# A change to a kernel

A Trainium2 kernel in raw Bass. Each change is traced through the code before it is run; then its result is given, and at the end why.

## The inputs

From the reference program:

~~~python
kernel_name = 'mk_gps_d2_gnn_r8_21a7ee'
~~~

The reference program's inputs, by name, type and shape:

~~~text
x: float32 [1250, 512]
src: int32 [20000]
dst: int32 [20000]
edge_attr_8: float32 [20000, 8]
L0_gnn_ln_g: float32 [512]
L0_gnn_ln_b: float32 [512]
L0_gnn_Wq: float32 [512, 512]
L0_gnn_bq: float32 [512]
L0_gnn_Wk: float32 [512, 512]
L0_gnn_bk: float32 [512]
L0_gnn_Wv: float32 [512, 512]
L0_gnn_bv: float32 [512]
L0_gnn_W1: float32 [512, 512]
L0_gnn_b1: float32 [512]
L0_gnn_W2: float32 [512, 512]
L0_gnn_b2: float32 [512]
L0_mix_Wqkv: float32 [1536, 512]
L0_mix_Wout: float32 [512, 512]
L0_mix_bout: float32 [512]
L0_ffn_Wg: float32 [512, 8]
L0_ffn_bg: float32 [8]
L0_ffn_W1: float32 [8, 512, 256]
L0_ffn_b1: float32 [8, 256]
L0_ffn_W2: float32 [8, 256, 512]
L0_ffn_b2: float32 [8, 512]
L1_gnn_W1l: float32 [512, 512]
L1_gnn_b1l: float32 [512]
L1_gnn_W1r: float32 [512, 512]
L1_gnn_W2l: float32 [512, 512]
L1_gnn_b2l: float32 [512]
L1_gnn_W2r: float32 [512, 512]
L1_gnn_ln1_w: float32 [512]
L1_gnn_ln1_b: float32 [512]
L1_gnn_ln2_w: float32 [512]
L1_gnn_ln2_b: float32 [512]
L1_mix_Wq: float32 [512, 512]
L1_mix_Wk: float32 [512, 512]
L1_mix_Wv: float32 [512, 512]
L1_mix_Wo: float32 [512, 512]
L1_mix_bo: float32 [512]
L1_mix_proj: float32 [266, 64]
L1_ffn_Wg: float32 [512, 16]
L1_ffn_bg: float32 [16]
L1_ffn_We: float32 [16, 512, 512]
L1_ffn_be: float32 [16, 512]
~~~

## The kernel

This version passes the check below. Parts that the changes do not touch are left out, as marked.

~~~python
from collections import namedtuple
from contextlib import ExitStack
import concourse.bass as bass
from concourse import mybir
import numpy as np
P = 128
N = 1250
D = 512
E = 20000
H = 8
HD = D // H
NT = 10
NP = NT * P
# ... lines 14 to 16 left out
CH = [(0, 512), (512, 512), (1024, 256)]
# ... lines 18 to 20 left out
TILES = 166
# ... lines 22 to 25 left out
M = 266
# ... lines 27 to 37 left out
I32 = mybir.dt.int32
# ... lines 39 to 62 left out
    return c, np.broadcast_to(np.arange(NP, dtype=np.float16), (P, NP)).copy()
class Build:
# ... lines 65 to 67 left out
    def over(self, name, new, shape, dt=F32, words=0):
        return self.nc.alloc_sbuf_tensor_at(f"s{self.stage}_{new}", shape, dt, offset=self.where[name] + 4 * words)
    def tools(self, ctx, sems):
        nc = self.nc
        self.stage = n = self.stage + 1
        def sb(name, shape, dt=F32):
            self.where[name] = -(-nc.sbuf_base // 32) * 32
            return ctx.enter_context(nc.sbuf_tensor(f"s{n}_{name}", shape, dt))
        ps = lambda name, shape, dt=F32: ctx.enter_context(nc.psum_tensor(f"s{n}_{name}", shape, dt))
        self.held = held = []
        ctx.callback(self.clear, held)
        s = namedtuple("Semaphores", sems)(*[self.semaphore(f"{n}_{self.stage}") for n in sems.split()])
        return sb, ps, s
# ... lines 81 to 84 left out
    def semaphore(self, name):
        self.held.append(self.nc.alloc_semaphore(name))
        return self.held[-1]
def chain(eng, sem):
    n = [0]
    def link(ins):
        n[0] += 1
        ins.then_inc(sem, 1)
        eng.wait_ge(sem, n[0])
# ... lines 94 to 124 left out
def chunks(w, c0=0, cw=D):
    return [w[:, c, c0:c0 + cw] for c in range(w.shape[1])]
# ... lines 127 to 181 left out
def prepare(b, top):
    nc, a = b.nc, b.a
    psb, _, _ = b.tools(top, "")
    b.cst = psb("cst", [P, 1056 + BITS])
    b.iota_h = psb("iota_h", [P, NP], F16)
    b.starts = psb("starts", [1, 16], I32)
    b.steps = psb("steps", [1, TILES // BITS + 1], I32)
    b.cols = psb("cols", [P, 28])
    b.deg = psb("deg", [P, NT])
    b.few = psb("few", [1, 1], I32)
    b.R0 = psb("R0", [P, NT, D])
    b.xnT = psb("xnT", [P, KC, NP])
    b.rs = psb("rs", [P, NT])
    b.q_dram = nc.dram_tensor("q_dram", (NP, D), F32).ap()
    b.k_dram = nc.dram_tensor("k_dram", (NP, D), F32).ap()
    b.v_dram = nc.dram_tensor("v_dram", (NP, D), F32).ap()
# ... lines 198 to 200 left out
    b.sort = top.enter_context(ExitStack())
    psb, _, so = b.tools(b.sort, "scattered")
    b.scattered = so.scattered
    psb("xg_reg", [P, KC * NP])
    b.xgT = xgT = b.over("xg_reg", "xgT", [P, KC, NP])
    b.rec = rec = psb("rec", [EP, ET, RW])
    b.rowid = rowid = psb("rowid", [EP, ET], I32)
    b.ids_i = ids_i = psb("ids_i", [EP, 2, ET], I32)
    with ExitStack() as ctx:
        sb, ps, s = b.tools(ctx, "cst_in iota_in x_in ids_in ew_in gb_in zeroed stats roots root2 scaled xn tp tp_free onehot "
                                "chain_v counted offs_ps based pairs mm mm_free ids rec_ready pad_ready zero_in "
                                "pad_out kv_sb consts lnb")
        w_in = [b.semaphore(f"w_in{i}") for i in range(2)]
        kv_out = [b.semaphore(f"kv_out{i}") for i in range(4)]
# ... lines 215 to 233 left out
        before = sb("before", [EP, EP], BF16)
        picks = [sb(f"pick{i}", [EP, 3, WB]) for i in range(2)]
        hilo = b.over("pick0", "hilo", [EP, 2, ET], I32)
        off = sb("off", [HI, 4])
        off_i = sb("off_i", [HI, 2], I32)
        place_f = sb("place_f", [EP, 12])
        pos = sb("pos", [EP, 3, 12], I32)
        bank = [ps(f"bank{i}", [P, D]) for i in range(8)]
# ... lines 242 to 250 left out
        block = ctx.enter_context(nc.Block())
        @block.sync
        def _(sp):
# ... lines 254 to 267 left out
            sp.dma_start(b.iota_h[:, :], a["c_iota"]).then_inc(s.iota_in, 16)
# ... lines 269 to 280 left out
        def _(pool):
# ... lines 282 to 291 left out
            for t in range(SORTED_EARLY):
                if t % 12 == 0:
                    pool.wait_ge(s.ids, t // 12 + 1)
                nc.gpsimd.indirect_dma_start(
                    out=b.rec_dram, out_offset=bass.IndirectOffsetOnAxis(ap=rowid[:, t:t + 1], axis=0),
                    in_=rec[:, t, :], in_offset=None).then_inc(b.scattered, 16)
# ... lines 298 to 330 left out
        def _(dve):
# ... lines 332 to 339 left out
            for part in range(4):
                t = slice(part * QT, (part + 1) * QT)
                v.tensor_tensor(oh[:EP, t, 0:HI], hilo[:, 0, t].unsqueeze(2).broadcast_to([EP, QT, HI]),
                                cst[:EP, 256:256 + HI].unsqueeze(1).broadcast_to([EP, QT, HI]), ALU.is_equal)
                v.tensor_tensor(oh[:EP, t, HI:], hilo[:, 1, t].unsqueeze(2).broadcast_to([EP, QT, LO]),
                                cst[:EP, 256 + HI:256 + HI + LO].unsqueeze(1).broadcast_to([EP, QT, LO]),
                                ALU.is_equal).then_inc(s.onehot, 1)
# ... lines 347 to 381 left out
            v.tensor_copy(rec[:, :, 2].bitcast(I32), ids_i[:, 1, :])
# ... lines 383 to 387 left out
            def place(g):
                t0 = 12 * g
                nt = sum(k for _, k in GROUPS[g])
                for t, k in GROUPS[g]:
# ... lines 392 to 395 left out
                    v.scalar_tensor_tensor(out=pick[:, 0:k, 0:EP], in0=src[:, :, 0:EP], scalar=1.5,
                                           in1=before[:, :].unsqueeze(1).broadcast_to([EP, k, EP]), op0=ALU.is_ge, op1=ALU.mult)
                    v.tensor_tensor(pick[:, 0:k, EP:WB].rearrange("p t (i l) -> p t i l", i=2),
                                    src[:, :, EP:WB].rearrange("p t (i l) -> p t i l", i=2),
                                    oh[:EP, t:t + k, HI:].unsqueeze(2).broadcast_to([EP, k, 2, LO]), ALU.mult).then_inc(s.mm_free, 1)
# ... lines 401 to 431 left out
            v.tensor_copy(lnb[:, :, :], b.cols[:, KC:2 * KC].unsqueeze(2).broadcast_to([P, KC, P])).then_inc(s.lnb, 1)
# ... lines 433 to 508 left out
def linear_attention(b, top):
    nc, a, cst = b.nc, b.a, b.cst
    ident = cst[:, 0:128]
    with ExitStack() as ctx:
        sb, ps, s = b.tools(ctx, "fa fa_free fd fd_free kmax kexp qsub qexp qn v_in krow qT_in ctx_in cv ca "
                                "dst_oh dst_ps dst_sb deg_out deg_in degmax q_in")
        w_in = [b.semaphore(f"mw_in{i}") for i in range(3)]
# ... lines 516 to 531 left out
        hilo = sb("hilo", [EP, 2, ET], I32)
# ... lines 533 to 535 left out
        WORDS = TILES // BITS + 1
# ... lines 537 to 541 left out
        bank = [ps(f"bank{i}", [P, D]) for i in range(8)]
        block = ctx.enter_context(nc.Block())
# ... lines 544 to 560 left out
        def _(pool):
            for t in range(SORTED_EARLY, ET):
                nc.gpsimd.indirect_dma_start(
                    out=b.rec_dram, out_offset=bass.IndirectOffsetOnAxis(ap=b.rowid[:, t:t + 1], axis=0),
                    in_=b.rec[:, t, :], in_offset=None).then_inc(b.scattered, 16)
            pool.wait_ge(b.scattered, 16 * ET)
        @block.tensor
        def _(pe):
# ... lines 569 to 588 left out
            for m in range(KC):
                for c0, cw in CH:
                    dst = fill_a()
                    for c in range(KC):
                        last = nc.tensor.matmul(dst[:, 0:cw], w[1][:, c, m * P:(m + 1) * P], b.xnT[:, c, c0:c0 + cw],
# ... lines 594 to 596 left out
            for t, k in THREES:
                last = nc.tensor.matmul(bank[7][:k * HB, 0:k * LB], oh_hi[:EP, t * HB:(t + k) * HB],
                                        oh_lo[:EP, t:t + k, :], start=(t == 0), stop=(k < 3), skip_group_check=True)
# ... lines 600 to 619 left out
            pe.wait_ge(s.v_in, NT)
# ... lines 621 to 628 left out
            for m in range(KC):
                pe.wait_ge(s.ctx_in, m + 1)
                for c0, cw in CH:
                    dst = fill_a()
                    nc.tensor.matmul(dst[:, 0:cw], cx[:, m, :], qT[:, m, c0:c0 + cw], start=True, stop=True).then_inc(s.fa, 1)
# ... lines 634 to 636 left out
        def _(act):
# ... lines 638 to 646 left out
            for m in range(KC):
                for c0, cw in CH:
                    empty(kT[:, m, c0:c0 + cw], cw, None)
# ... lines 650 to 658 left out
            act.sem_inc(s.v_in, NT)
# ... lines 660 to 669 left out
            for m in range(KC):
                for c0, cw in CH:
                    empty(b.xnT[:, m, c0:c0 + cw], cw, None)
            act.wait_ge(s.fa_free, n[0])
        @block.vector
        def _(dve):
# ... lines 676 to 679 left out
            link(nc.vector.tensor_tensor(step[:, :, :], b.iota_h[0:1, 0:WORDS * BITS].unsqueeze(2).broadcast_to([1, WORDS * BITS, NT - 1]),
                                         begin[:, :].unsqueeze(1).broadcast_to([1, WORDS * BITS, NT - 1]), ALU.is_equal))
            link(nc.vector.tensor_reduce(steps[:, 0:WORDS * BITS], step[:, :, :], AX.X, ALU.add))
            by_word = steps[:, 0:WORDS * BITS].rearrange("p (w i) -> p w i", w=WORDS)
            link(nc.vector.tensor_tensor(by_word, by_word, cst[0:1, 1056:1056 + BITS].unsqueeze(1).broadcast_to([1, WORDS, BITS]), ALU.mult))
            link(nc.vector.tensor_reduce(steps[:, WORDS * BITS:], by_word, AX.X, ALU.add))
            nc.vector.tensor_copy(b.steps[:, :], steps[:, WORDS * BITS:])
            nc.vector.tensor_tensor(oh_hi[:EP, :].rearrange("p (t h) -> p t h", h=HB), hilo[:, 0, :].unsqueeze(2).broadcast_to([EP, ET, HB]),
                                    cst[:EP, 128:128 + HB].unsqueeze(1).broadcast_to([EP, ET, HB]), ALU.is_equal)
            nc.vector.tensor_tensor(oh_lo[:EP, :, :], hilo[:, 1, :].unsqueeze(2).broadcast_to([EP, ET, LB]),
                                    cst[:EP, 128:128 + LB].unsqueeze(1).broadcast_to([EP, ET, LB]),
                                    ALU.is_equal).then_inc(s.dst_oh, 1)
# ... lines 692 to 696 left out
            each = lambda x: x.unsqueeze(2).broadcast_to([P, H, HD])
# ... lines 698 to 727 left out
    b.sort.close()
def groups_of(b, pe):
    at = pe.alloc_register()
    pe.reg_mov(at, 0)
    for t in range(TILES):
# ... lines 733 to 736 left out
def edge_scores(b, top):
    nc, a = b.nc, b.a
    psb, _, _ = b.tools(top, "")
    b.AT = psb("AT", [P, NT, NP], F32R)
    b.AT_dram = nc.dram_tensor("AT_dram", (P, NT, NP), F32).ap()
    b.vals = psb("vals", [P, NT, D])
    b.den = psb("den", [P, NT, 3 * H])
    b.fold = top.enter_context(ExitStack())
    psb, _, _ = b.tools(b.fold, "")
    b.w12 = psb("w12", [P, KC, D])
    b.b12 = psb("b12", [P, D])
    b.mid = top.enter_context(ExitStack())
    psb, _, _ = b.tools(b.mid, "")
    b.recs = psb("recs", [P, ST, RW])
    b.W = psb("W", [P, ST, H])
    b.identb = psb("identb", [P, P], BF16)
    b.w12_in = b.semaphore("w12_in")
    b.w1T, b.w2 = b.over("AT", "w1T", [P, KC, D], F32, KC * NP), b.over("AT", "w2", [P, KC, D], F32, KC * (NP + D))
    with ExitStack() as ctx:
        sb, ps, s = b.tools(ctx, "loaded loaded1 qh ql identb zeroed ids idsT dist away ohT qe prod red wv_in vs vs_free v_sb")
        KB = 8
        arrived = [b.semaphore(f"k_in{i}") for i in range(KB)]
# ... lines 759 to 765 left out
        v_out = [b.semaphore(f"v_out{i}") for i in range(2)]
        wv = b.over("AT", "wv", [P, KC, D], F32, KC * NP)
# ... lines 768 to 774 left out
        recs, W, cst = b.recs, b.W, b.cst
        QUADS = -(-TILES // 4)
        quad = lambda v: range(4 * v, min(4 * v + 4, TILES))
        block = ctx.enter_context(nc.Block())
        @block.sync
        def _(sp):
            by_lane = b.rec_dram.rearrange("(p t) w -> p t w", p=P)
            sp.dma_start(recs[:, 0:KB, :], by_lane[:, 0:KB, :]).then_inc(s.loaded, 16)
            sp.dma_start(recs[:, KB:ST, :], by_lane[:, KB:ST, :]).then_inc(s.loaded1, 16)
# ... lines 784 to 787 left out
            for j in range(NT):
                sp.wait_ge(s.v_sb, j + 1)
                sp.dma_start(b.v_dram[j * P:(j + 1) * P, :], vrow[:, j % 2, :]).then_inc(v_out[j % 2], 16)
# ... lines 791 to 795 left out
        def _(pool):
            pool.wait_ge(s.loaded, 16)
            for t in range(TILES):
# ... lines 799 to 802 left out
                nc.gpsimd.indirect_dma_start(out=kbuf[t % KB][:, :], out_offset=None, in_=b.k_dram,
                                             in_offset=bass.IndirectOffsetOnAxis(ap=recs[:, t, 2:3].bitcast(I32), axis=0)
                                             ).then_inc(arrived[t % KB], 16)
        @block.scalar
        def _(act):
# ... lines 808 to 818 left out
            for k, n in ((0, P), (1, TILES - P)):
# ... lines 820 to 824 left out
        def _(dve):
            nc.vector.tensor_copy(b.identb[:, :], cst[:, 0:128]).then_inc(s.identb, 1)
            nc.vector.memset(idsT[1][:, :], 0.0).then_inc(s.zeroed, 1)
            nc.vector.memset(W[:, TILES:ST, :], 0.0)
# ... lines 829 to 831 left out
            def heads(t):
                dve.wait_ge(s.prod, t + 1)
                nc.vector.tensor_reduce(W[:, t, :], prod[t % 4][:, :].rearrange("p (h d) -> p h d", h=H), AX.X,
# ... lines 835 to 849 left out
            for t in range(TILES):
# ... lines 851 to 854 left out
                dve.wait_ge(arrived[t % KB], 16 * (t // KB + 1))
# ... lines 856 to 860 left out
            heads(TILES - 1)
            dve.wait_ge(s.red, TILES)
        @block.tensor
        def _(pe):
            pe.wait_ge(s.identb, 1)
            b.words = [pe.value_load(b.steps[0:1, w:w + 1], min_val=0, max_val=2 ** BITS - 1) for w in range(TILES // BITS + 1)]
# ... lines 867 to 869 left out
            for k, n in ((0, P), (1, TILES - P)):
                nc.tensor.transpose(psD[k][0:n, 0:P], recs[:, k * P:k * P + n, 0], cst[:, 0:128]).then_inc(s.ids, 1)
# ... lines 872 to 880 left out
            for v in range(QUADS):
# ... lines 882 to 884 left out
                for i in quad(v):
# ... lines 886 to 890 left out
                    nc.tensor.matmul(psQ[t % 4][:, :], lhs, qh[:, bass.ds(g, 1), :].rearrange("p t d -> p (t d)"), start=True, stop=False)
                    nc.tensor.matmul(psQ[t % 4][:, :], lhs, ql[:, bass.ds(g, 1), :].rearrange("p t d -> p (t d)"), start=False,
# ... lines 893 to 895 left out
                        if k == 0 and c == 0:
                            pe.wait_ge(s.wv_in, 32)
                        if k >= 2 and c == 0:
                            pe.wait_ge(s.vs_free, k - 1)
                        lhs = xgT[:, c, (k - 1) * P:k * P] if k else b.cols[:, KC + c:KC + c + 1].broadcast_to([P, P])
                        ins = nc.tensor.matmul(psV[k % 2][:, :], lhs, wv[:, c, :], start=(c == 0), stop=(c == KC - 1))
                        if c == KC - 1:
                            ins.then_inc(s.vs, 1)
# ... lines 904 to 909 stand in the diff
        Wt = sb("Wt", [P, G * P])
        Ft = sb("Ft", [P, G, P])
# ... lines 912 to 918 stand in the diff
        cf = sb("cf", [H, ST + 2])
        mc = sb("mc", [H, 2, ST])
        UV = sb("UV", [H, 2, ST + 2])
        LR = sb("LR", [H, 16, 2, G])
        LRb = sb("LRb", [P, 2, G])
        b1 = sb("b1", [P, KC, P])
        bank = [ps(f"sb{i}", [P, D]) for i in range(8)]
        W, recs = b.W, b.recs
        ident = cst[:, 0:128]
        flat = lambda x: x[:, :, :].rearrange("p g e -> p (g e)")
        by_group = lambda g0, g1: W[:, :, :].rearrange("p (t g) h -> p t (g h)", t=16)[:, :, g0 * H:g1 * H]
        third = lambda n: (4 * n, min(4 * n + 4, G))
        block = ctx.enter_context(nc.Block())
# ... lines 932 to 936 left out
        def _(dve):
            link = chain(dve, s.c)
            v = nc.vector
            v.tensor_copy(srep[:, :, :, :], recs[:, 0:ST, 3].rearrange("p (t g) -> p g t", t=16).unsqueeze(2).broadcast_to([P, G, H, 16])).then_inc(s.srep_s, 1)
            v.scalar_tensor_tensor(out=Wg[:, :, :, :].rearrange("p g h t -> p t (g h)"), in0=W[:, :, :].rearrange("p (t g) h -> p t (g h)", t=16),
                                   scalar=SCALE, in1=recs[:, 0:ST, 4:RW],
                                   op0=ALU.mult, op1=ALU.mult).then_inc(s.srep_s, 1)
            v.memset(Fs[:, 0:G * P].rearrange("p (g e) -> p g e", g=G)[:, :, 0:1], -BIG)
            v.memset(Fs[:, G * P:G * P + 1], -BIG)
# ... lines 946 to 953 left out
            link(v.tensor_scalar(Fs[:, 0:G * P].rearrange("p (g e) -> p g e", g=G)[:, :, 1:P], T[:, :, 1:P], -BIG, None, ALU.mult))
            dve.wait_ge(s.evac, 6)
            link(v.tensor_tensor_scan(flat(T), Fs[:, 0:G * P], Wt[:, :], -BIG, ALU.add, ALU.max))
            link(v.tensor_tensor_scan(flat(B)[:, ::-1], Fs[:, 1:G * P + 1][:, ::-1], flat(T)[:, ::-1], -BIG, ALU.add, ALU.max))
# ... lines 958 to 966 left out
            link(v.tensor_copy(Y[:, 0:2, :].rearrange("h q (t g) -> h q t g", t=16),
                               bank[0][:H, 0:16 * 2 * G].rearrange("h (t q g) -> h q t g", t=16, q=2)))
# ... lines 969 to 976 left out
            def carry(n):
                for q in range(2):
                    for g in range(*third(n)):
                        last = v.scalar_tensor_tensor(out=B[:, g, :], in0=M[q][:, g, :], scalar=LRb[:, q, g:g + 1], in1=B[:, g, :],
# ... lines 981 to 987 left out
                v.tensor_tensor(by_group(g0, g1), Wg[:, g0:g1, :, :].rearrange("p g h t -> p t (g h)"),
                                bank[3 + n][:, 0:(g1 - g0) * P].rearrange("p (x t) -> p t x", t=16), ALU.subtract).then_inc(s.less, 1)
            carry(0)
            carry(1)
            subtract(0)
            carry(2)
            subtract(1)
            subtract(2)
# ... lines 996 to 1001 stand in the diff
                pe.wait_ge(s.srep_s, which + 1)
                for n in range(3):
                    for g in range(*third(n)):
                        last = nc.tensor.transpose(bank[3 * which + n][:, (g - 4 * n) * P:(g - 4 * n + 1) * P],
                                                   src[:, g, :, :].rearrange("p h t -> p (h t)"), ident)
                    last.then_inc(s.tps, 1)
            def ends_of(q, dst):
                for t in range(16):
                    last = nc.tensor.matmul(dst[:H, t * 2 * G:(t + 1) * 2 * G], ident[:, t:t + 113:16],
# ... lines 1011 to 1035 left out
        def _(act):
            for which, dst in ((0, flat(Ft)), (1, Wt)):
                for n in range(3):
                    w = (min(4 * n + 4, G) - 4 * n) * P
# ... lines 1040 to 1047 left out
            nc.scalar.activation(Y[:, 2:4, :].rearrange("h q (t g) -> h q t g", t=16),
                                 bank[1][:H, 0:16 * 2 * G].rearrange("h (t q g) -> h q t g", t=16, q=2), ACT.Copy).then_inc(s.carried, 1)
            for q, e in ((0, 0), (1, P - 1)):
                for g in range(G):
                    last = nc.scalar.activation(M[q][:, g, :], Ft[:, g, :], ACT.Square, bias=Ft[:, g, e:e + 1], scale=-1.0)
                last.then_inc(s.squared, 1)
                act.wait_ge(s.squared, q + 1)
                nc.scalar.activation(M[q][:, :, :], M[q][:, :, :], ACT.Copy, scale=-BIG).then_inc(s.minus, 1)
                folded(b.w12[:, q, :])
            folded(b.w12[:, 2, :])
            for n in range(3):
                g0, g1 = third(n)
                act.wait_ge(s.less, n + 1)
                nc.scalar.activation(by_group(g0, g1), by_group(g0, g1), ACT.Exp).then_inc(s.tpw, 1)
# ... lines 1062 to 1079 stand in the diff
        A32 = [sb(f"A32_{i}", [P, NP]) for i in range(2)]
        acc = ps("acc", [P, 2, 4, D])
# ... lines 1082 to 1087 stand in the diff
            for j in range(NT):
                sp.wait_ge(s.counts, 3 * (j + 1))
                sp.dma_start(b.AT_dram[:, j, :], A32[j % 2][:, :]).then_inc(s.stored, 16)
# ... lines 1091 to 1102 stand in the diff
            nc.vector.memset(zeros[:, :], 0.0).then_inc(s.zeroed, 1)
# ... lines 1104 to 1109 stand in the diff
                                        ALU.subtract).then_inc(s.split, 1)
                dve.wait_ge(s.split, k + 1)
            for t in range(TILES):
                i, u = t % 2, t // 2
                if t % PART == 0:
# ... lines 1115 to 1127 stand in the diff
                i, u = t % 2, t // 2
                into = lambda k, w: acc[:, bass.ds(g & 1, 1), k, 0:w].rearrange("p s w -> p (s w)") if t else acc[:, 0, k, 0:w]
# ... lines 1130 to 1138 stand in the diff
        def _(act):
            def clear(j):
                for k, w in enumerate(WIDE):
                    last = nc.scalar.activation(acc[:, j % 2, k, 0:w], zeros[:, 0:w], ACT.Copy)
                last.then_inc(s.ready, 1)
            act.wait_ge(s.zeroed, 1)
            clear(0)
            clear(1)
            for j in range(NT):
                if j < NT - 1:
                    end = act.value_load(b.starts[0:1, j + 1:j + 2], min_val=1, max_val=TILES)
                    act.wait_ge(s.used, end)
                else:
                    act.wait_ge(s.used, TILES)
# ... lines 1153 to 1155 left out
                pV, pA = acc[:, j % 2, 3, :], acc[:, j % 2, :, :]
                for out, src in ((b.vals[:, j, :], pV), (b.den[:, j, :], pA[:, 2, 256:256 + 3 * H])):
                    nc.scalar.activation(out, src, ACT.Copy).then_inc(s.kept, 1)
                for k, (c0, cw) in enumerate(CH):
                    nc.scalar.activation(A32[j % 2][:, c0:c0 + cw], pA[:, k, 0:cw], ACT.Copy).then_inc(s.counts, 1)
                if j + 2 < NT:
                    act.wait_ge(s.kept, 2 * (j + 1))
                    act.wait_ge(s.counts, 3 * (j + 1))
                    clear(j + 2)
                act.wait_ge(s.counts, 3 * (j + 1))
# ... lines 1166 to 1171 stand in the diff
    sp.dma_start(b.wall[:, e, 2 * D:4 * D].rearrange("p (c n) -> p c n", c=2), row_chunks(b.a["L0_ffn_W2"][e])).then_inc(b.wall_in, 16)
def expert_of(eng, words, regs, k):
    eng.reg_mov(regs[k % 3], (words[k // 7] >> (3 * (k % 7))) & (EXP0 - 1))
    return eng.snap(regs[k % 3], min_val=0, max_val=EXP0 - 1)
def block_in(nc, b, k, out, x_in):
    nc.gpsimd.indirect_dma_start(out=out, out_offset=None, in_=b.x_rows,
                                 in_offset=bass.IndirectOffsetOnAxis(ap=b.rows[:, k:k + 1], axis=0)).then_inc(x_in[k % 4], 16)
def attention_out(b, top):
    nc, a, cst = b.nc, b.a, b.cst
    ident = cst[:, 0:128]
    b.route = top.enter_context(ExitStack())
    psb, _, _ = b.tools(b.route, "")
    b.wall = psb("wall", [P, EXP0, 4 * D])
    b.rows = b.over("den", "rows", [P, BLOCKS], I32, 128)
    b.experts = b.over("den", "experts", [P, 4], I32, 160)
    b.b1 = psb("b1", [P, EXP0, HID0])
    b.x_rows = nc.dram_tensor("x_rows", (NP, D), F32).ap()
    b.wall_in = b.semaphore("wall_in")
    with ExitStack() as ctx:
        sb, ps, s = b.tools(ctx, "fa fa_free fd fd_free fv fv_half fv_free lg lg_free pf pf_free b_in listed routed g_in normed biased stats sd scaled xf cv cp "
                                "consts expd shifted sums hot inv rows stored kept w12h w12l woh wol wo_used mixh mixl vTl")
        EARLY = 4
        wo_in = [b.semaphore(f"wo_in{c}") for c in range(KC)]
# ... lines 1195 to 1207 left out
        place, both = sb("place", [P, EXP0]), sb("both", [P, NT, EXP0], BF16)
# ... lines 1209 to 1212 left out
        rank_i = b.over("vals", "rank_i", [P, 3, 2 * NT], I32, 5 * D + 248)
# ... lines 1214 to 1216 left out
        per_e, per_i = sb("per_e", [P, 3, EXP0]), sb("per_i", [P, EXP0], I32)
        b.pos, b.best = b.over("den", "pos", [P, NT, 2], I32), b.over("den", "best", [P, NT, 2], F32, 24)
        b.comb = b.over("den", "comb", [P, NT, EXP0], F32, 48)
# ... lines 1220 to 1229 left out
        bank = [ps(f"bank{i}", [P, D]) for i in range(8)]
        _, _, z = b.tools(ctx, "xt xts hid hb gel ht hts sec ysb wl_in")
        XB, YB = 4, 3
        x_in = [b.semaphore(f"x_in{i}") for i in range(XB)]
        y_out = [b.semaphore(f"y_out{i}") for i in range(YB)]
        over = lambda name, shape, words: b.over("xnT", name, shape, F32, words)
# ... lines 1236 to 1245 left out
        each = lambda x, nt: x.unsqueeze(2).broadcast_to([P, nt, EXP0])
        col = lambda x, nt: x.broadcast_to([P, nt, EXP0])
        block = ctx.enter_context(nc.Block())
        @block.sync
        def _(sp):
# ... lines 1251 to 1258 left out
            sp.dma_start(b.b1[:, :, :].rearrange("p e n -> p (e n)"), a["L0_ffn_b1"].rearrange("e n -> (e n)").unsqueeze(0).broadcast_to([P, EXP0 * HID0])
# ... lines 1260 to 1307 left out
        def _(dve):
# ... lines 1309 to 1311 left out
            def weigh(t):
                v.tensor_tensor(vals[:, t, :].rearrange("p (h d) -> p h d", h=H), vals[:, t, :].rearrange("p (h d) -> p h d", h=H),
                                rden[:, t, :].unsqueeze(2).broadcast_to([P, H, HD]), ALU.mult).then_inc(s.normed, 1)
            link(v.tensor_tensor(rden[:, :, :], b.den[:, :, 0:H], b.den[:, :, H:2 * H], ALU.add))
            link(v.scalar_tensor_tensor(out=rden[:, :, :], in0=rden[:, :, :], scalar=1e-16, in1=b.den[:, :, 2 * H:3 * H],
# ... lines 1317 to 1347 left out
            def choose(t):
# ... lines 1349 to 1356 left out
                link(v.tensor_tensor(two[:, t, :, :], e8.unsqueeze(1).broadcast_to([P, 2, EXP0]),
                                     chosen[:, :].unsqueeze(2).broadcast_to([P, 2, EXP0]), ALU.is_equal))
# ... lines 1359 to 1363 left out
            def ranks(t):
# ... lines 1365 to 1369 left out
                link(v.tensor_tensor(mp[:, :, :], two[:, t, :, :], place[:, :].unsqueeze(1).broadcast_to([P, 2, EXP0]), ALU.mult))
                link(v.tensor_reduce(rank[:, t, :], mp[:, :, :], AX.X, ALU.add))
            pairs = lambda x: x.rearrange("p t k -> p (t k)")
            wide = lambda x, m, n: x.unsqueeze(2).broadcast_to([P, m, n])
# ... lines 1374 to 1384 left out
            def lanes(t0, t1):
                n, m = slice(2 * t0, 2 * t1), 2 * (t1 - t0)
                link(v.tensor_tensor(at_lane[:, n, :], wide(lo[:, n], m, P), iota.unsqueeze(1).broadcast_to([P, m, P]), ALU.is_equal))
                if t0 == 0:
                    link(v.tensor_scalar(node[:, :], b.iota_h[:, 0:NT * P:P], pidx, None, ALU.add))
                ids = node[:, t0:t1].unsqueeze(2).unsqueeze(3).broadcast_to([P, t1 - t0, 2, P])
# ... lines 1391 to 1423 left out
            link(v.tensor_tensor(pick[:, :, :], two[:, :, :, :].rearrange("p t k e -> p (t k) e"), first.unsqueeze(1).broadcast_to([P, 2 * NT, EXP0]),
# ... lines 1425 to 1429 left out
            v.tensor_tensor(in_block[:, :, :], wide(hi[:, 1, :], 2 * NT, NB), iota[:, 0:NB].unsqueeze(1).broadcast_to([P, 2 * NT, NB]),
                            ALU.is_equal).then_inc(s.hot, 1)
            lanes(6, 8)
            expert = of_b[:, 0, :]
            link(v.tensor_tensor(per_b[:, :, :], iota[:, 0:NB].unsqueeze(2).broadcast_to([P, NB, EXP0]),
                                 upto.unsqueeze(1).broadcast_to([P, NB, EXP0]), ALU.is_ge))
            link(v.tensor_reduce(expert, per_b[:, :, :], AX.X, ALU.add))
            link(v.tensor_scalar(expert, expert, float(EXP0 - 1), None, ALU.min))
            link(v.tensor_tensor(of_b[:, 1, :].rearrange("p (w k) -> p w k", k=7), expert.rearrange("p (w k) -> p w k", k=7),
                                 cst[:, 1056:1056 + 21:3].unsqueeze(1).broadcast_to([P, 4, 7]), ALU.mult))
# ... lines 1440 to 1451 left out
            v.tensor_tensor(b.best[:, :, :], b.best[:, :, :], total[:, 1, :].unsqueeze(2).broadcast_to([P, NT, 2]), ALU.mult)
            link(v.tensor_tensor(lgs[:, :, :], lgs[:, :, :], both[:, :, :], ALU.mult))
            link(v.tensor_tensor(b.comb[:, :, :], lgs[:, :, :], total[:, 1, :].unsqueeze(2).broadcast_to([P, NT, EXP0]), ALU.mult))
# ... lines 1455 to 1460 left out
            def biased(k):
# ... lines 1462 to 1465 left out
                v.tensor_tensor(pre[k % 2][:, :], hidb[k % 2][:, 0:HID0], b.b1[:, bass.ds(e, 1), :].rearrange("p e n -> p (e n)"),
# ... lines 1467 to 1532 left out
        def _(pe):
# ... lines 1534 to 1604 left out
            def hidden(k):
# ... lines 1606 to 1609 left out
                for c in range(KC):
                    last = nc.tensor.matmul(hidb[k % 2][:, 0:HID0], xT[k % 2][:, c, :],
                                            b.wall[:, bass.ds(of[k], 1), c * HID0:(c + 1) * HID0].rearrange("p e n -> p (e n)"),
# ... lines 1613 to 1621 left out
            def second(k):
# ... lines 1623 to 1625 left out
                for m in range(2):
                    last = nc.tensor.matmul(secb[k % 2][:, :], hT[k % 2][:, m, :],
                                            b.wall[:, bass.ds(of[k], 1), 2 * D + m * D:2 * D + (m + 1) * D].rearrange("p e n -> p (e n)"),
# ... lines 1629 to 1643 left out
    b.route.close()
    b.fold.close()
def sage(b, top):
    nc, a, cst = b.nc, b.a, b.cst
    ident = cst[:, 0:128]
    with ExitStack() as ctx:
        sb, ps, s = b.tools(ctx, "fa fa_free fy fy_half fy_free fd fd_free stats sd scaled xn z_in hn hw hb h1 cv  "
                                "mid at_in w_in b_in lnv_in x3a wv_in wk_in whi wll wrl xf xlo x_out xh xl wvh wvl wkh wkl fv fv_free b2_in c24 cbt cbs b_hi b_st bb bbs acc")
# ... lines 1652 to 1662 left out
        xT_in = [b.semaphore(f"xT_in{i}") for i in range(len(CH))]
# ... lines 1664 to 1666 left out
        bank = [ps(f"bank{i}", [P, D]) for i in range(8)]
        R0, xn, xnT, AT = b.R0, b.vals, b.xnT, b.AT
        GB = 4
        g_in = [b.semaphore(f"g_in{i}") for i in range(GB)]
# ... lines 1671 to 1682 left out
        wk = b.over("AT", "wk", [P, KC, D], F32, 2 * KC * NP)
        VW = HD + 1
# ... lines 1685 to 1688 left out
        b.where_wkl, b.where_wkh = b.where["y_lo"] + 4 * LEFT, b.where["y_lo"] + 4 * (LEFT + H * M)
        wkh = b.wkh = b.over("y_lo", "wkh", [P, KC, D], F32R, LEFT + H * M)
        A32 = b.over("AT", "A32", [P, NT, NP])
        VEC = (("L1_gnn_b1l", "L1_gnn_ln1_w", "L1_gnn_ln1_b"), ("L1_gnn_b2l", "L1_gnn_ln2_w", "L1_gnn_ln2_b"))
        block = ctx.enter_context(nc.Block())
        @block.sync
        def _(sp):
# ... lines 1696 to 1700 left out
            for i in range(2):
# ... lines 1702 to 1709 left out
                else:
                    sp.wait_ge(s.acc, 4)
# ... lines 1712 to 1720 left out
            for i, (c0, cw) in enumerate(CH):
                sp.dma_start(xnT[:, :, c0:c0 + cw], xT_dram[:, :, c0:c0 + cw]).then_inc(xT_in[i], 16)
# ... lines 1723 to 1725 left out
        def _(pe):
# ... lines 1727 to 1762 left out
            def aggregate(layer):
                pe.wait_ge(s.fy_free, NT * (layer + 1))
                n, m = fd.n, fa.n
                for yes, A, dt in ((1, AT, F32R), (0, A32, F32)):
# ... lines 1767 to 1798 left out
        def _(act):
# ... lines 1800 to 1829 left out
            for layer, rows in ((0, h), (1, xn)):
# ... lines 1831 to 1837 left out
                for t in range(NT + 1):
# ... lines 1839 to 1853 left out
                    if layer and 4 <= t < 4 + len(CH):
                        act.wait_ge(xT_in[t - 4], 16)
                        c0, cw = CH[t - 4]
                        nc.scalar.activation(xh[:, :, c0:c0 + cw], xnT[:, :, c0:c0 + cw], ACT.Copy).then_inc(s.xh, 1)
            fv = Emptier(act, bank[6:8], s.fv, s.fv_free)
            for t in range(NT):
                src = fv.take()
                fv.done(nc.scalar.activation(v32[:, t, :, 0:HD], src[:, :].rearrange("p (h d) -> p h d", h=H), ACT.Copy))
# ... lines 1862 to 1867 left out
        def _(dve):
# ... lines 1869 to 1896 left out
            def expert_sums(t):
                for k in range(2):
                    n = 2 * t + k
                    dve.wait_ge(g_in[n % GB], 16 * (n // GB + 1))
                    if k:
                        dve.wait_ge(s.acc, n)
                    v.scalar_tensor_tensor(out=R0[:, t, :], in0=yg[n % GB], scalar=b.best[:, t, k:k + 1], in1=R0[:, t, :],
                                           op0=ALU.mult, op1=ALU.add).then_inc(s.acc, 1)
                dve.wait_ge(s.acc, 2 * t + 2)
# ... lines 1906 to 1915 left out
            for layer, out in ((0, h), (1, xn)):
# ... lines 1917 to 1922 left out
                for t in range(NT + 3):
# ... lines 1924 to 1931 left out
                    if layer and 5 <= t < 5 + len(CH):
                        c0, cw = CH[t - 5]
                        dve.wait_ge(s.xh, t - 4)
                        v.tensor_tensor(xl[:, :, c0:c0 + cw], xnT[:, :, c0:c0 + cw], xh[:, :, c0:c0 + cw], ALU.subtract).then_inc(s.xl, 1)
# ... lines 1936 to 1952 left out
        def _(pool):
            for n in range(2 * NT):
                if n >= GB:
                    pool.wait_ge(s.acc, n - GB + 1)
                nc.gpsimd.indirect_dma_start(out=yg[n % GB], out_offset=None, in_=b.y_slots,
                                             in_offset=bass.IndirectOffsetOnAxis(ap=b.pos[:, n // 2, n % 2:n % 2 + 1], axis=0)
# ... lines 1959 to 1985 left out
def performer(b, top):
# ... lines 1987 to 1989 left out
    NORM = float(HD) ** -0.25
    VW = HD + 1
    with ExitStack() as ctx:
        sb, ps, s = b.tools(ctx, "w_in whs wls p_in p_zero ones_in bo biased cv "
# ... lines 1994 to 2020 left out
        kmax, kb, qmax, qb, den, rd = (sb(n, [P, NT, H]) for n in ("kmax", "kb", "qmax", "qb", "den", "rd"))
# ... lines 2022 to 2026 left out
        we_in = [b.semaphore(f"we_in{c}") for c in range(KC)]
# ... lines 2028 to 2036 left out
        bank = [ps(f"bank{i}", [P, D]) for i in range(8)]
# ... lines 2038 to 2042 left out
        def _(sp):
            W = ("L1_mix_Wq", "L1_mix_Wo")
            sp.wait_ge(s.p_zero, 1)
            for i in range(2):
                sp.dma_start(pj[i * HD:(i + 1) * HD, i, :], a["L1_mix_projT"]).then_inc(s.p_in, 16)
            for i in range(2):
                if i:
                    sp.wait_ge(s.wls, i)
                sp.dma_start(wst[:, :, :], row_chunks(a[W[i]])).then_inc(s.w_in, 16)
# ... lines 2052 to 2059 left out
            for c in range(KC):
                sp.dma_start(wes[:, c, :], w[:, bass.ds(e, 1), c, :]).then_inc(we_in[c], 16)
            sp.dma_start(be[:, :], a["L1_ffn_be"][bass.ds(e, 1), :].broadcast_to([P, D])).then_inc(s.be_in, 16)
# ... lines 2063 to 2237 left out
        def _(act):
            f = nc.scalar.activation
            fs = Emptier(act, bank[0:4], s.fs, s.fs_free)
            def transposed(nsq):
                for k in range(KC * len(CH)):
# ... lines 2243 to 2246 left out
                    f(sq[k % 2][:, 0:cw], src[:, 0:cw], ACT.Square, scale=NORM).then_inc(s.sqs, 1)
# ... lines 2248 to 2251 left out
            for r in range(2):
# ... lines 2253 to 2260 left out
                for h in range(4):
                    f(cT[:VW, 4 * r + h, :], bank[4 + h][:VW, 0:M], ACT.Copy).then_inc(s.ctx_in, 1)
# ... lines 2263 to 2318 left out
        def _(dve):
# ... lines 2320 to 2359 left out
            for k in range(len(GH) + 3):
                if 1 <= k <= len(GH):
# ... lines 2362 to 2364 left out
                    for t in range(nt):
                        if before - nt + t:
                            dve.wait_ge(s.scr, before - nt + t)
                        v.scalar_tensor_tensor(out=scratch[:, :], in0=eq[(k - 1) % 3][:, t, :], scalar=EPS, in1=ks[:, h, :],
                                               op0=ALU.add, op1=ALU.mult, accum_out=den[:, t0 + t, h:h + 1]).then_inc(s.scr, 1)
                    dve.wait_ge(s.scr, before)
                    v.reciprocal(rd[:, t0:t0 + nt, h:h + 1], den[:, t0:t0 + nt, h:h + 1]).then_inc(s.rden, 1)
                if k < len(GH):
                    t0, nt, h = GH[k]
                    for t in range(t0, t0 + nt):
                        n += 1
                        dve.wait_ge(s.dq, n)
                        v.tensor_reduce(qmax[:, t, h:h + 1], bank[(n - 1) % 3][:, 0:M], AX.X, ALU.max, negate=True).then_inc(s.kmx, 1)
# ... lines 2378 to 2455 left out
~~~

## The check

Each version is built for the chip and then run in the instruction-level simulator with its race detector on. The run must end, and the outputs must be finite and agree with the reference within bounds. A version can fail by a data race, a semaphore race, a deadlock, NaN or inf, wrong values, a read of memory that it has not written, or a refusal by the build. The simulator fills memory that was never written with NaN and refuses most reads of bytes that still belong to an earlier tile. The race detector takes semaphore waits and drains, with what follows from them, as order. Queue order serves between TensorE's matmuls and transposes, except in the row-tile case below; on another engine it does not order a compute instruction's write after an earlier compute instruction's read, whatever the distance. It also counts as data races, when nothing orders them, two engines on one PSUM bank and 32-partition quadrant, reads included; two matmuls from different row tiles of one tiling mode into one bank and quadrant; and two Pool instructions in which different Q7 cores both read or both write the same 16 partitions, the cores being counted from each operand's start partition. A wait on an engine's compute instruction covers its earlier compute instructions. Most reads of SBUF or PSUM bytes last written under another tensor's name are refused, padding included.

## Change 1, to the kernel above

~~~diff
--- before.py
+++ after.py
@@ -904,6 +904,11 @@
 def edge_softmax(b, top):
     nc, cst = b.nc, b.cst
     G = ST // 16
+    VB = 8
+    b.ring = top.enter_context(ExitStack())
+    psb, _, _ = b.tools(b.ring, "")
+    b.vbuf = [psb(f"vbuf{i}", [P, D]) for i in range(VB)]
+    b.v_arrived = [b.semaphore(f"v_in{i}") for i in range(VB)]
     with ExitStack() as ctx:
         sb, ps, s = b.tools(ctx, "c srep_s tpw tps evac ends sel selc carried squared minus back spread tb fin less fw fw_free row1")
         srep, Wg = sb("srep", [P, G, H, 16]), sb("Wg", [P, G, H, 16])
@@ -912,7 +917,7 @@
         Fs = sb("Fs", [P, G * P + 4])
         B = sb("B", [P, G, P])
         T = sb("T", [P, G, P])
-        M = [sb(f"M{q}", [P, G, P]) for q in range(2)]
+        M = [b.over("AT", f"M{q}", [P, G, P], F32, q * G * P) for q in range(2)]
         X = sb("X", [P, 4, G])
         Y = sb("Y", [H, 4, ST])
         nf = sb("nf", [H, ST])
@@ -996,6 +1001,8 @@
         @block.gpsimd
         def _(pool):
             nc.gpsimd.tensor_copy(b1[:, :, :], b.cols[:, 8:8 + KC].unsqueeze(2).broadcast_to([P, KC, P])).then_inc(s.row1, 1)
+            for t in range(VB):
+                gather_values(b, t)
         @block.tensor
         def _(pe):
             for which, src in ((0, srep), (1, Wg)):
@@ -1062,18 +1069,21 @@
             folded(b.w12[:, 3, :])
             folded(b.b12[:, :])
             act.wait_ge(s.tpw, 3)
+def gather_values(b, t):
+    k = t % len(b.vbuf)
+    b.nc.gpsimd.indirect_dma_start(out=b.vbuf[k][:, :], out_offset=None, in_=b.v_dram,
+                                   in_offset=bass.IndirectOffsetOnAxis(ap=b.recs[:, t, 2:3].bitcast(I32), axis=0)
+                                   ).then_inc(b.v_arrived[k], 16)
 def edge_sums(b, top):
     nc = b.nc
     with ExitStack() as ctx:
         sb, ps, s = b.tools(ctx, "zeroed made0 made1 oh0 oh1 used ready kept counts rounded stored split cv")
-        VB = 8
-        arrived = [b.semaphore(f"v_in{i}") for i in range(VB)]
+        vbuf, arrived, VB = b.vbuf, b.v_arrived, len(b.vbuf)
         made, oh_s = (s.made0, s.made1), (s.oh0, s.oh1)
         ohf = [sb(f"ohf{i}", [P, P]) for i in range(2)]
-        ohb = [sb(f"ohb{i}", [P, P], BF16) for i in range(2)]
+        ohb = [ohf[i][:, :].bitcast(BF16)[:, 1::2] for i in range(2)]
         ohd = [sb(f"ohd{i}", [P, NP], BF16) for i in range(2)]
         vw = [sb(f"vw{i}", [P, D]) for i in range(2)]
-        vbuf = [sb(f"vbuf{i}", [P, D]) for i in range(VB)]
         W3 = sb("W3", [P, ST, 3 * H], BF16)
         rest = sb("rest", [P, ST, H])
         zeros = sb("zeros", [P, D])
@@ -1082,6 +1092,7 @@
         WIDE = (512, 512, 256 + 3 * H, D)
         recs, W = b.recs, b.W
         PART = ST // 8
+        Wp = [acc[:, i, 2, 256 + 3 * H:256 + 3 * H + PART * H].rearrange("p (t h) -> p t h", h=H) for i in range(2)]
         block = ctx.enter_context(nc.Block())
         @block.sync
         def _(sp):
@@ -1091,12 +1102,9 @@
                 sp.wait_ge(s.stored, 16 * (j + 1))
         @block.gpsimd
         def _(pool):
-            for t in range(TILES):
-                if t >= VB:
-                    pool.wait_ge(made[t % 2], (t - VB) // 2 + 1)
-                nc.gpsimd.indirect_dma_start(out=vbuf[t % VB][:, :], out_offset=None, in_=b.v_dram,
-                                             in_offset=bass.IndirectOffsetOnAxis(ap=recs[:, t, 2:3].bitcast(I32), axis=0)
-                                             ).then_inc(arrived[t % VB], 16)
+            for t in range(VB, TILES):
+                pool.wait_ge(made[t % 2], (t - VB) // 2 + 1)
+                gather_values(b, t)
         @block.vector
         def _(dve):
             link = chain(dve, s.cv)
@@ -1104,6 +1112,7 @@
             def split(k):
                 part = slice(k * PART, (k + 1) * PART)
                 link(nc.vector.tensor_copy(W3[:, part, 0:H], W[:, part, :]))
+                link(nc.vector.tensor_copy(Wp[k % 2], W[:, part, :]))
                 link(nc.vector.tensor_tensor(rest[:, part, :], W[:, part, :], W3[:, part, 0:H], ALU.subtract))
                 link(nc.vector.tensor_copy(W3[:, part, H:2 * H], rest[:, part, :]))
                 nc.vector.tensor_tensor(W3[:, part, 2 * H:3 * H], rest[:, part, :], W3[:, part, H:2 * H],
@@ -1115,13 +1124,13 @@
                     split(t // PART)
                 if t >= 2:
                     dve.wait_ge(s.used, t - 1)
-                nc.vector.tensor_scalar(ohb[i][:, :], b.iota_h[:, 0:P], recs[:, t, 0:1], None, ALU.is_equal)
                 nc.vector.tensor_scalar(ohd[i][:, :], b.iota_h[:, :], recs[:, t, 1:2], None, ALU.is_equal)
                 nc.vector.tensor_scalar(ohf[i][:, :], b.cst[:, 128:256], recs[:, t, 0:1], None, ALU.is_equal).then_inc(oh_s[i], 1)
                 dve.wait_ge(arrived[t % VB], 16 * (t // VB + 1))
                 nc.vector.tensor_tensor(vw[i][:, :].rearrange("p (h d) -> p h d", h=H),
                                         vbuf[t % VB][:, :].rearrange("p (h d) -> p h d", h=H),
-                                        W[:, t, :].unsqueeze(2).broadcast_to([P, H, HD]), ALU.mult).then_inc(made[i], 1)
+                                        Wp[t // PART % 2][:, t % PART, :].unsqueeze(2).broadcast_to([P, H, HD]),
+                                        ALU.mult).then_inc(made[i], 1)
         @block.tensor
         def _(pe):
             for t, g in groups_of(b, pe):
@@ -1130,9 +1139,9 @@
                 pe.wait_ge(s.ready, g + 1)
                 pe.wait_ge(oh_s[i], u + 1)
                 for k, (c0, cw) in enumerate(CH):
-                    nc.tensor.matmul(into(k, cw), ohb[i][:, :], ohd[i][:, c0:c0 + cw], start=False, stop=False, skip_group_check=True)
+                    nc.tensor.matmul(into(k, cw), ohb[i], ohd[i][:, c0:c0 + cw], start=False, stop=False, skip_group_check=True)
                 den = acc[:, bass.ds(g & 1, 1), 2, 256:256 + 3 * H].rearrange("p s w -> p (s w)") if t else acc[:, 0, 2, 256:256 + 3 * H]
-                nc.tensor.matmul(den, ohb[i][:, :], W3[:, t, :], start=False, stop=False, skip_group_check=True)
+                nc.tensor.matmul(den, ohb[i], W3[:, t, :], start=False, stop=False, skip_group_check=True)
                 pe.wait_ge(made[i], u + 1)
                 nc.tensor.matmul(into(3, D), ohf[i][:, :], vw[i][:, :], start=False, stop=False, skip_group_check=True).then_inc(s.used, 1)
         @block.scalar
@@ -1166,6 +1175,7 @@
                 nc.scalar.activation(b.AT[:, j, :], A32[j % 2][:, :], ACT.Copy).then_inc(s.rounded, 1)
             act.wait_ge(s.kept, 2 * NT)
             act.wait_ge(s.rounded, NT)
+    b.ring.close()
     b.mid.close()
 def expert_in(sp, b, e):
     sp.dma_start(b.wall[:, e, 0:2 * D].rearrange("p (c n) -> p c n", c=KC), row_chunks(b.a["L0_ffn_W1"][e])).then_inc(b.wall_in, 16)
~~~

### Trace

1. Hunks in order.
- a. `edge_softmax`: new stack `b.ring` holds eight `b.vbuf` tiles `[P, D]` fp32 and eight semaphores `b.v_arrived`.
- b. `M[q]` becomes an alias over `AT` at word offset `q * G * P`.
- c. The Pool block of `edge_softmax` issues `gather_values(b, t)` for t = 0..7.
- d. `gather_values` is added; `edge_sums` takes `vbuf` and `arrived` from `b`; `ohb[i]` becomes the view `ohf[i][:, :].bitcast(BF16)[:, 1::2]`.
- e. `Wp[i]` is a PSUM view of `acc[:, i, 2, ...]` from column `256 + 3 * H`, `PART * H` wide.
- f. The Pool loop of `edge_sums` starts at t = 8.
- g. `split(k)` gains a VectorE copy of `W[:, part, :]` into `Wp[k % 2]`.
- h. The `ohb` write goes; the `vw` product reads `Wp` in place of `W`.
- i. The matmuls take `ohb[i]` unsliced.
- j. `b.ring.close()` precedes `b.mid.close()`.

2. Sizes. `ST` is left out. `third` covers three groups of up to four, so G is 9 to 12; `W[:, TILES:ST, :]` with `G = ST // 16` puts ST at 176 or 192. With 176: G = 11, PART = 22, `PART * H` = 176, and `Wp` spans columns 280 to 455. With 192 it spans 280 to 471. Both lie inside the 512 columns. The numbers below use 176.

3. Space. The ring adds 8 × 2048 = 16384 bytes per partition to `edge_softmax`; the two `M` tiles leave, 2 × 11 × 128 × 4 = 11264 bytes. Net growth is 5120 bytes; the total cannot be formed. `edge_sums` loses 512 bytes of `ohb`. `b.ring` opens after `b.mid` and closes before it, so the stack order holds.

4. Alias `M`. Does it land on live bytes? `M` takes words 0 to 2815 of `AT`. `w1T` starts at `KC * NP`; `xnT` is `[P, KC, NP]` over D = 512, so KC = 4 and the offset is 5120. No overlap. ScalarE writes `M[q]` with the `ACT.Square` activation before `carry` reads it, as before, and `b.AT[:, j, :]` is written under its own name in `edge_sums`. Whether `edge_scores` keeps something in the low words is in lines left out.

5. Gather counts. `v_arrived[k]` gets its first 16 in `edge_softmax`. In `edge_sums`, `dve.wait_ge(arrived[t % VB], 16 * (t // VB + 1))` asks 16 at t = 0..7, 32 at t = 8, and 336 on slot 5 at t = 165, which is the 21st gather into that slot (5, 13, ..., 165). The semaphores sit in the `held` list of `b.ring`, because `b.semaphore` runs before the next `b.tools`, so they are cleared only at hunk j. The refill wait at t = 8 is `made[0] >= 1`, the product of tile 0, unchanged. `recs[:, t, 2:3]` and `v_dram` are written in `edge_scores`; the waits that finish the `v_out` stores are left out.

6. View `ohb`. The upper half of fp32 1.0 is bf16 1.0, and of 0.0 is 0.0, so the odd halfwords carry the one-hot. The start is 2 bytes past a word, a multiple of the element size, which the Trainium skill, SBUF — State Buffer, gives as the start rule. `ohf[i]` is written by the instruction that increments `oh_s[i]`, which TensorE awaits, and its rewrite waits `s.used >= t - 1`. The tensor name stays `ohf`. Equality of `cst[:, 128:256]` with `iota_h[:, 0:P]` rests on lines left out.

7. Operand legality of `Wp`. The copy writes fp32 into PSUM from VectorE; the product has one PSUM input and one SBUF input. Both are legal. `link` orders the copy before the product on VectorE.

8. Banks. `acc` is `[P, 2, 4, D]` fp32: each `acc[:, s, k, :]` is 2048 bytes, one bank, index 4s + k. `Wp[0]` lies in bank 2 and `Wp[1]` in bank 6, on all 128 partitions. Bank 2 is also the target of `into(2, 256)` and `den` for even groups, of `clear(j)` with width `256 + 3 * H` = 280, and of the ScalarE evacuation `pA[:, 2, ...]`. The columns are disjoint from `Wp`, so values are untouched; with `start=False` everywhere no written-bits change. The Trainium skill, PSUM — Partial Sum Buffer, states that two engines in one bank and quadrant collide even at disjoint columns, and that guards go by bank, not address. The check counts the same.

9. First trip: is `Wp[0]` ordered against `clear(0)`? VectorE runs `memset(zeros...).then_inc(s.zeroed, 1)`, then at t = 0 `split(0)`: the `W3` copy, then `tensor_copy(Wp[0], ...)` into bank 2. ScalarE runs `act.wait_ge(s.zeroed, 1)`, then `clear(0)`, whose k = 2 activation writes `acc[:, 0, 2, 0:280]`, bank 2. Both follow the memset. VectorE's waits before its copy are on `s.cv`, its own chain; it never waits on `s.ready`. ScalarE's next wait, `s.used`, comes after both clears. Neither write is ordered after the other: two engines, bank 2, all four quadrants.

10. Product against TensorE at t = 0. TensorE waits `s.ready >= 1` and `oh_s[0] >= 1`, then writes bank 2 through `into(2, 256)` and `den`. After the `oh_s[0]` increment VectorE waits only on `arrived[0]` and reads `Wp[0][:, 0, :]` from bank 2. `pe.wait_ge(made[i], u + 1)` stands after those matmuls, before the bank 3 matmul only. The read and the writes are unordered, and t = 0 fixes `acc[:, 0, ...]` statically, so this pair exists for any input.

11. Middle and last trips. At t = 22 `split(1)` writes bank 6 ahead of the `s.used >= 21` wait, with matmuls of tiles 20 and 21 possibly open. For every t, the product meets that tile's matmuls whenever `g & 1` equals `t // PART % 2`. At t = 165, `165 // 22 % 2` = 1 selects bank 6, and the last group j = 9 also uses slot 1. ScalarE's evacuations and later clears add further unguarded pairs.

12. Ranking. A build refusal is possible through the 5120 added bytes or the strided stationary operand, but no printed line shows one. Semaphore counts close in step 5, and no wait cycle is added. The bank 2 conflicts of steps 9 and 10 are unordered on every schedule and come at the start of `edge_sums`. The forecast is a data race, first between the VectorE copy into `Wp[0]` and ScalarE's `clear(0)`.

Verdict before the run: it fails with a data race (chance of passing: 3 in 100).

### Result

The version failed with a data race.

~~~text
PsumBankConflict: PSUM bank conflict (core 0): DVE WRITE(s11_acc) and the earlier Activation WRITE(s11_acc) both use PSUM bank 2, partitions 0-31, and nothing orders them: the earlier instruction is Activation instruction #271 and engine DVE is only synchronized with Activation instructions through #268.
Prior Instruction I-18374 : ACT Activation out=[dt.float32@s11_acc_set+1024:[[4096, 128], [1, 280]]] in=[dt.float32@s11_zeros_set:[[512, 128], [1, 280]], 0, 1, 0] func=ActivationFunctionType.Copy 
Current Instruction I-9374 : DVE TensorCopy wait:S[cv_11]>=1 out=[dt.float32@s11_acc_set+1304:[[4096, 128], [1, 176]]] in=[dt.float32@s7_W_set:[[1408, 128], [1, 176]]]  update:S[cv_11]++1
~~~

## Trying a fix

Step 9 found it: `tensor_copy` into `Wp[0]` (+1304, 176 wide) against `clear(0)` (+1024, 280 wide), bank 2; step 10's product is the same slip. `acc` fills all eight banks, so no free bank exists: the repair takes the weights from SBUF `W`, removing both accesses.

~~~diff
--- before.py
+++ after.py
@@ -1093,5 +1093,4 @@
         recs, W = b.recs, b.W
         PART = ST // 8
-        Wp = [acc[:, i, 2, 256 + 3 * H:256 + 3 * H + PART * H].rearrange("p (t h) -> p t h", h=H) for i in range(2)]
         block = ctx.enter_context(nc.Block())
         @block.sync
@@ -1113,5 +1112,4 @@
                 part = slice(k * PART, (k + 1) * PART)
                 link(nc.vector.tensor_copy(W3[:, part, 0:H], W[:, part, :]))
-                link(nc.vector.tensor_copy(Wp[k % 2], W[:, part, :]))
                 link(nc.vector.tensor_tensor(rest[:, part, :], W[:, part, :], W3[:, part, 0:H], ALU.subtract))
                 link(nc.vector.tensor_copy(W3[:, part, H:2 * H], rest[:, part, :]))
@@ -1130,6 +1128,5 @@
                 nc.vector.tensor_tensor(vw[i][:, :].rearrange("p (h d) -> p h d", h=H),
                                         vbuf[t % VB][:, :].rearrange("p (h d) -> p h d", h=H),
-                                        Wp[t // PART % 2][:, t % PART, :].unsqueeze(2).broadcast_to([P, H, HD]),
-                                        ALU.mult).then_inc(made[i], 1)
+                                        W[:, t, :].unsqueeze(2).broadcast_to([P, H, HD]), ALU.mult).then_inc(made[i], 1)
         @block.tensor
         def _(pe):
~~~

VectorE then touches no byte of `acc`, so its conflicts with ScalarE and TensorE vanish. The early gathers, the `M` alias and the `ohb` view stay. No space is added, and `chain` counts its own links, so the dropped copy needs no new number. The remaining risk is a fault hidden behind the first: the strided bf16 stationary operand, or gather counts across the two blocks. Step 5 closes the counts, so a pass is likely. Chance of passing: 90 in 100.

The patched version passed the check.

The run confirms that, with VectorE's accesses to `acc` gone, the check finds no further fault; the patched version was not run on a chip. The patch cures the fault and adds no wait. It gives up one part of the change, the copy of the weights in spare PSUM columns. The early gathers, the `M` alias and the `ohb` view stay, and passed together, not each alone.

## Why change 1 failed

The rule that decides the case is the check's, and the Trainium skill, PSUM — Partial Sum Buffer, states it too: two engines in one bank and 32-partition quadrant conflict even at disjoint columns when nothing orders them. Before the change, the printed VectorE lines of `edge_sums` did not touch `acc`, and TensorE waited on `s.ready` before it wrote there. A chip would be harmed when the two writes overlap in time: the same page reports a collision error and mostly dropped writes (not run on a chip).

The trace in hindsight. Step 9 decided it, on the bank arithmetic of step 8, and named the reported pair. One clause of step 8 is too broad and does not bear on the verdict: with `start=False` no written-bits are cleared, but by the PSUM page a matmul without `first_mm` still sets the bit of an element it writes where that bit is clear. Step 2 inferred ST with its line left out; the message's row of 1408 = 176 × 8 and width 176 confirm ST = 176. The further conflicts of steps 10 and 11, the product reading `Wp` against matmuls among them, were not reached; the patched version lacks them, since `Wp` is gone. Steps 3 to 6 rested partly on left-out lines: the space total, the low words of `AT`, the `v_out` waits, and `cst[:, 128:256]` against `iota_h`. The failing version built, and the patched version keeps those edits and passed, which settles them for the check only.

To carry over. When a change places data in spare columns of a PSUM tile, work out the bank and the 32-partition quadrants of the new view and list every other engine that touches the same bank and quadrant; each such pair must be ordered, by a semaphore wait or by what follows from one, since disjoint columns do not separate them.
